# A change to a kernel

A Trainium2 kernel in raw Bass. Each change is traced through the code before it is run; then its result is given, and at the end why.

## The inputs

From the reference program:

~~~python
kernel_name = 'mk_seq_preln_d1_jaxref_r4_d938a2'
_drawn_inputs = setup_inputs
def setup_inputs(seed: int=0):
    np.random.seed(seed)
    _w = jnp.asarray
    def _L0_attn_setup():
        import jax, jax.numpy as jnp
        import numpy as np
        H = 1024
        D = H // 4
        key = jax.random.key(seed)
        k1, k2, k3, k4, k5 = jax.random.split(key, 5)
        x = jax.random.normal(k1, (4, 1024, H), dtype=jnp.float32)
        s_in = 1.0 / np.sqrt(H)
        Wqkv = jax.random.normal(k2, (H, 3 * D), dtype=jnp.float32) * s_in
        bqkv = jax.random.normal(k3, (3 * D,), dtype=jnp.float32) * 0.01
        Wo = jax.random.normal(k4, (D, H), dtype=jnp.float32) * (1.0 / np.sqrt(D))
        bo = jax.random.normal(k5, (H,), dtype=jnp.float32) * 0.01
        return {'x': x, 'Wqkv': Wqkv, 'bqkv': bqkv, 'Wo': Wo, 'bo': bo}
    _L0_attn_in = _L0_attn_setup()
    def _L0_ffn_setup():
        import jax, jax.numpy as jnp
        import numpy as np
        HID, INT, LAT, NE, K = (1024, 2048, 512, 8, 2)
        LN_EPS = 1e-05
        def _layernorm(x, gamma, beta):
            mu = jnp.mean(x, axis=-1, keepdims=True)
            var = jnp.var(x, axis=-1, keepdims=True)
            return (x - mu) * jax.lax.rsqrt(var + LN_EPS) * gamma + beta
        key = jax.random.key(seed)
        ks = jax.random.split(key, 8)
        s = lambda d: 1.0 / np.sqrt(d)
        return {'hidden_states': jax.random.normal(ks[0], (4, 512, HID), jnp.float32), 'gate_w': jax.random.normal(ks[1], (HID, NE), jnp.float32) * s(HID), 'up_w': jax.random.normal(ks[2], (HID, INT), jnp.float32) * s(HID), 'down_w': jax.random.normal(ks[3], (INT, HID), jnp.float32) * s(INT), 'fc1_w': jax.random.normal(ks[4], (HID, LAT), jnp.float32) * s(HID), 'fc2_w': jax.random.normal(ks[5], (LAT, HID), jnp.float32) * s(LAT), 'expert_w': jax.random.normal(ks[6], (LAT, LAT), jnp.float32), 'ln_gamma': jnp.ones((HID,), jnp.float32), 'ln_beta': jnp.zeros((HID,), jnp.float32)}
    _L0_ffn_in = _L0_ffn_setup()
    _d = {'L0_attn_x': _L0_attn_in['x'], 'L0_attn_Wqkv': _L0_attn_in['Wqkv'], 'L0_attn_bqkv': _L0_attn_in['bqkv'], 'L0_attn_Wo': _L0_attn_in['Wo'], 'L0_attn_bo': _L0_attn_in['bo'], 'L0_ffn_gate_w': _L0_ffn_in['gate_w'], 'L0_ffn_up_w': _L0_ffn_in['up_w'], 'L0_ffn_down_w': _L0_ffn_in['down_w'], 'L0_ffn_fc1_w': _L0_ffn_in['fc1_w'], 'L0_ffn_fc2_w': _L0_ffn_in['fc2_w'], 'L0_ffn_expert_w': _L0_ffn_in['expert_w'], 'L0_ffn_ln_gamma': _L0_ffn_in['ln_gamma'], 'L0_ffn_ln_beta': _L0_ffn_in['ln_beta']}
    _x0 = _d['L0_attn_x']
    _d['L0_attn_x'] = jax.random.normal(jax.random.fold_in(jax.random.key(seed), 1), (2, 2048, 1024), dtype=_x0.dtype)
    del _x0
    return _d
def setup_inputs(seed=0):
    import zlib
    import numpy as np
    out = dict(_drawn_inputs(seed))
    spreads = {'L0_ffn_ln_gamma': (1.0, 0.2), 'L0_ffn_ln_beta': (0.0, 0.1)}
    factors = {'L0_attn_bqkv': 4.043, 'L0_attn_bo': 5.323}
    for name, (base, spread) in spreads.items():
        noise = np.random.default_rng([zlib.crc32(name.encode()), seed]).standard_normal(out[name].shape)
        drawn = base * np.exp(spread * noise) if base else spread * noise
        out[name] = jnp.asarray(drawn.astype(out[name].dtype))
    for name, factor in factors.items():
        out[name] = (out[name] * factor).astype(out[name].dtype)
    return out
~~~

## The kernel

This version passes the check below. Parts that the changes do not touch are left out, as marked.

~~~python
from contextlib import ExitStack
import concourse.bass as bass
from concourse import mybir
ALU = mybir.AluOpType
ACT = mybir.ActivationFunctionType
AX = mybir.AxisListType
F32 = mybir.dt.float32
F32R = mybir.dt.float32r
I32 = mybir.dt.int32
H = 1024
S = 2048
NB = 2
# ... lines 13 to 16 left out
NBK = 4
# ... lines 18 to 22 left out
class Event:
    def __init__(self, sem, keys, by=1, parts=1):
        self.sem, self.by, self.parts, self.n = sem, by, parts, 0
        self.keys = list(keys)
        self.at = {k: by * parts * (i + 1) for i, k in enumerate(self.keys)}
# ... lines 28 to 31 left out
    def up(self, key):
        assert self.keys[self.n // self.parts] == key, (key, self.keys[self.n // self.parts])
        self.n += 1
        return self.sem, self.by
# ... lines 36 to 38 left out
    def up(self):
        self.n += 1
        return self.sem, 1
# ... lines 42 to 45 left out
        self.eng, self.met = eng, {}
    def wait_ge(self, sem, value):
        if self.met.get(id(sem), 0) < value:
            self.met[id(sem)] = value
            self.eng.wait_ge(sem, value)
# ... lines 51 to 77 left out
def layer(nc, x, wqkv, bqkv, wo, bo, gate, upw, down0, down1, expt, fc2, gamma, beta, quad_c,
          x1d, x2d, qd, kd, vd, e2d, ups, downs, out):
    ctx = ExitStack()
    with ctx:
        def sem(name):
            return ctx.enter_context(nc.semaphore(name))
        def ev(name, keys, by=1, parts=1):
            return Event(sem(name), keys, by, parts)
        def dma(name, keys, parts=1):
            return Event(sem(name), keys, 16, parts)
        def sb(name, shape, kb, dt=F32):
            return nc.alloc_sbuf_tensor_at(name, shape, dt, offset=BASE + int(kb * KB))
# ... lines 90 to 108 left out
        rst2 = sb("rst2", [128, 8], 220.3125)
        tmp2 = sb("tmp2", [128, 8], 220.34375)
        nm2 = sb("nm2", [128, 8], 220.75)
# ... lines 112 to 134 left out
        stageA = [sb(f"sta{i}", [128, 1024], kb) for i, kb in enumerate((128, 132, 212, 136, 140))]
        pb = [sb(f"pb{i}", [128, 4, 256], kb) for i, kb in enumerate((128, 132, 136, 140, 188))]
        pt = [[sb(f"pt{b}{p}", [128, 16, 256], 64 + 32 * b + 16 * p, F32R) for p in range(2)] for b in range(2)]
        prob = sb("prob", [128, 2048], 128)
        qs = [sb("q0", [128, 2, 2, 256], 136, F32R), sb("q1", [128, 2, 2, 256], 140, F32R)]
        woh = sb("woh", [128, 2, 1024], 144, F32R)
        wol = sb("wol", [128, 2, 1024], 152, F32R)
        aT = [sb("ath", [128, 2, 256], 160, F32R), sb("atl", [128, 2, 256], 162, F32R)]
# ... lines 143 to 156 stand in the diff
        def xbuf(name, kb):
            return [sb(name + p, [128, 4, 512], kb + d, F32R) for p, d in (("h", 0), ("l", 8))]
        xopA, xopB, xopC = xbuf("xopA", 112), xbuf("xopB", 192), xbuf("xopC", 164)
        xop_first = {(0, 1): xbuf("xop01", 16), (0, 2): xbuf("xop02", 64)}
        xop_next = {1: xbuf("xop1", 92), 2: xbuf("xop2", 72)}
# ... lines 162 to 166 left out
        wring = [pair(f"wr{i}", kb) for i, kb in enumerate((180, 184, 128))]
# ... lines 168 to 190 left out
        GS = range(32)
        PAIRS = range(16)
        QUARTERS = range(4)
        TURN = {K: [K + 3] for K in range(LAST - 3)}
        for i, s in enumerate((41, 43, 45, 47, 49, 51, 53, 58, 59, 60)):
            TURN.setdefault(LAST - 60 + s, []).append(LAST + i)
        WSEQ = [0, 1, 2] + [k for K in sorted(TURN) for k in TURN[K]]
        WAT = {K: i for i, K in enumerate(WSEQ)}
# ... lines 199 to 223 left out
        p_s = ev("p_s", [(g, kb) for g in GS for kb in QUARTERS])
# ... lines 225 to 239 left out
        a_exp = ev("a_exp", [(g, kb) for g in GS for kb in QUARTERS])
        a_pt = ev("a_pt", [(g, u) for g in GS for u in QUARTERS])
# ... lines 242 to 265 left out
        v_mx = ev("v_mx", [(g, kb) for g in GS for kb in QUARTERS])
        v_nm = ev("v_nm", GS)
        v_tp = ev("v_tp", [(g, kb) for g in GS for kb in QUARTERS])
        v_sum = ev("v_sum", GS)
        v_rinv = ev("v_rinv", GS)
        v_stt = ev("v_stt", [(C, u) for C in PAIRS for u in QUARTERS])
# ... lines 272 to 306 left out
        g_xadd = ev("g_xadd", GS, 1, 2)
        g_pt = ev("g_pt", [(g, u) for g in GS for u in QUARTERS if (g, u) not in PT_DVE])
        g_x2 = ev("g_x2", GS)
# ... lines 310 to 318 left out
        d_cst = dma("d_cst", [0], 2)
        d_xh = dma("d_xh", [0], 4)
        d_xi = [dma(f"d_xi{i}", [c for c in range(8) if c % 2 == i], 4) for i in range(2)]
        d_st = [dma(f"d_st{i}", STG[i::5]) for i in range(5)]
        d_e2 = dma("d_e2", range(4), 2)
        d_pb = [dma(f"d_pb{b}", [k for i in range(b, 40, 5) for k in ([(i, 0), (i, 1)] if i >= 20 else [(i, 1)])])
                for b in range(5)]
        d_ps = [dma(f"d_ps{b}", range(b, 40, 5)) for b in range(5)]
        d_ksp = dma("d_ksp", range(4), 2)
        d_vsp = dma("d_vsp", range(4), 2)
        d_qsp = dma("d_qsp", range(8), 2)
# ... lines 330 to 342 stand in the diff
        d_gb = dma("d_gb", [0, 1])
        d_xr = [dma(f"d_xr{t}", range(NBK)) for t in range(8)]
        d_out = [dma(f"d_out{t}", list(range(NBK - 1)) + [(NBK - 1, hh) for hh in range(2 if t < 4 else 1)])
                 for t in range(8)]
        def stg_lo(k):
# ... lines 348 to 352 left out
        def pt_lo(g, u):
            return v_pt[g, u] if (g, u) in v_pt else g_pt[g, u]
# ... lines 355 to 376 left out
        def pe_slot(K):
            n, k = divmod(K, PER)
# ... lines 379 to 383 left out
            return a_exp[g, kb]
        def tok(g):
            return 2048 * ORDER[g // 16] + 128 * (g % 16)
        def rows(n, u):
            return 2048 * ORDER[n // 2] + 1024 * (n % 2) + 512 * u
# ... lines 389 to 401 stand in the diff
        x_sums = {"T3": ((0, 1), (1, 1), (0, 1), ALU.subtract), "T2": ((0, 0), (0, 1), (0, 0), ALU.add),
                  "T4": ((1, 0), (0, 0), (1, 0), ALU.subtract), "T1": ((0, 0), (1, 1), (0, 0), ALU.subtract)}
        h_of = {1: "11", 2: "12", 6: "11", 3: "12", 7: "11", 4: "22", 5: "21"}
        h_sums = {"S1": ("21", "21", "22", ALU.add), "S2": ("11", "21", "11", ALU.subtract),
                  "S4": ("12", "12", "11", ALU.subtract), "S3": ("11", "22", "11", ALU.subtract)}
# ... lines 407 to 420 left out
        def stg_parts(k):
# ... lines 422 to 428 left out
            cols = slice(256 * part, 256 * part + 256)
            return (wh[:, 4 * half:4 * half + 4, cols], wl[:, 4 * half:4 * half + 4, cols],
# ... lines 431 to 462 left out
        def _(eng):
# ... lines 464 to 477 left out
            def prep_load(i):
                b, (c, half) = i % 5, divmod(i, 2)
                cols = slice(256 * half, 256 * half + 256)
# ... lines 481 to 484 left out
                if c < 10:
                    eng.dma_start(pb[b][:, :, :], upw[c][:, :, cols]).then_inc(*d_pb[b].up((i, 1)))
                    return
                c -= 10
                eng.dma_start(pb[b][:, 0:2, :], down0[c][:, :, cols]).then_inc(*d_pb[b].up((i, 0)))
                if c >= 6:
                    w.wait_ge(*d_e2[3])
                eng.dma_start(pb[b][:, 2:4, :], (down1[c] if c < 6 else e2d[c - 6])[:, :, cols]
                              ).then_inc(*d_pb[b].up((i, 1)))
            def prep_store(i):
                b, (c, half) = i % 5, divmod(i, 2)
# ... lines 496 to 498 left out
            def prep(c, slot):
                for n in PREP[c, slot]:
                    i, k = divmod(n, 3)
# ... lines 502 to 515 left out
            def shuffle(g):
                for h in (g - 1, g - 2):
                    if h >= 0 and land(h) is land(g):
                        w.wait_ge(*pt_lo(h, 2))
                        w.wait_ge(*pt_lo(h, 3))
                if g == 0:
                    w.wait_ge(*slab_lo(7, 4))
                    w.wait_ge(*slab_lo(7, 5))
                    w.wait_ge(*stg_lo(("w", 2, 0)))
                n = 16 // halves(g)
                for h in range(halves(g)):
# ... lines 527 to 534 stand in the diff
                    if C == 0:
                        w.wait_ge(*d_qsp[7])
                        w.wait_ge(*slab_lo(7, 7))
                        w.wait_ge(*slab_lo(7, 6))
                    else:
                        w.wait_ge(*v_stt[C - 1, 2 * i + 1])
                    eng.dma_start(xt[i][:, :], xf[tok(g):tok(g) + 128, :]).then_inc(*d_x[i].up(g))
            def store1(C):
                for i in range(2):
                    g = 2 * C + i
                    w.wait_ge(*v_stt[C, 2 * i + 1])
                    eng.dma_start(x1d[tok(g):tok(g) + 128, :], x1t[i][:, :]).then_inc(*d_x1[i].up(g))
# ... lines 547 to 553 stand in the diff
                    eng.dma_start(kT[p][:, kb, :, :].rearrange("p d c -> p (d c)").bitcast(F32),
                                  kd[p, kb]).then_inc(*d_kl[kb].up(0))
            def load_v(d):
                w.wait_ge(*p_pv[7, d])
                for p in range(2):
# ... lines 559 to 572 left out
            for c in range(8):
                b, kb = divmod(c, 4)
# ... lines 575 to 600 left out
                for t in range(4):
                    prep(c, 8 + t)
                    if c == 7 and t <= 1:
                        shuffle(t)
# ... lines 605 to 609 left out
            def fetch(i):
# ... lines 611 to 613 left out
                n, k = divmod(K, PER)
# ... lines 615 to 625 left out
                w.wait_ge(*pt_lo(30, 3))
# ... lines 627 to 629 left out
            def load_x2(n, u, part, parts=1):
                for k in range(part, part + parts):
                    g = 8 * n + 4 * u + k
                    w.wait_ge(*d_x2[g % 2][g])
                load_cut(x2_of(n, u), d_in[u], (n, part + parts - 1), x2d[rows(n, u):rows(n, u) + 512, :],
                         4 * part, 4 * (part + parts))
            w.wait_ge(*p_s[1, 3])
# ... lines 637 to 665 stand in the diff
                    for k in range(3):
                        fetch(k)
                if C == 16:
                    fetch(3)
                if C >= 2:
# ... lines 671 to 684 left out
            for n in range(NBK):
                fin = n == NBK - 1
                for s in range(70):
                    turnover(PER * n + s)
                    if n == 0:
                        if s in (0, 2, 4, 6):
                            for u in range(4):
                                w.wait_ge(*v_stt[15, u])
                            w.wait_ge(*pt_lo(31, 2))
                            w.wait_ge(*pt_lo(31, 3))
                            load_x2(0, 1, s // 2)
# ... lines 696 to 704 left out
                    else:
                        t, step = divmod(s - 9, 4)
# ... lines 707 to 712 left out
                for s in range(70):
                    if not (fin and s >= 63):
                        turnover(PER * n + 70 + s)
                    if not fin:
                        if s < 4:
                            w.wait_ge(*p_up[n, 69])
                            load_x2(n + 1, 0, s)
                        if 39 <= s < 43:
                            w.wait_ge(*v_t2[n + 1, 0, 7])
                            load_x2(n + 1, 1, s - 39)
                        if s in (40, 45):
# ... lines 724 to 726 left out
                            else:
                                w.wait_ge(*p_up[0, 59])
                                for i in range(2):
                                    w.wait_ge(*d_x1[i][30 + i])
                                    w.wait_ge(*d_x2[i][30 + i])
# ... lines 732 to 747 left out
            def store_half(t, hh, done):
                r, cols = rows(n, 0) + 128 * t, slice(512 * hh, 512 * hh + 512)
                w.wait_ge(*done)
                eng.dma_start(of[r:r + 128, cols], xrl[t][:, cols]).then_inc(*d_out[t].up((n, hh)))
# ... lines 752 to 763 left out
        def _(eng):
# ... lines 765 to 789 left out
                for i in range(35, 40):
                    w.wait_ge(*d_ps[i % 5][i])
                for kb in range(4):
                    eng.activation(prob[:, 512 * kb:512 * kb + 512], ps[:, kb, :], ACT.Exp, bias=nm[:, 0:1],
                                   scale=1.0 / 16, accum_out=rs[:, kb:kb + 1]).then_inc(*a_exp.up((g, kb)))
# ... lines 795 to 807 stand in the diff
                w.wait_ge(*p_pv[C, d])
                if C:
                    w.wait_ge(*p_wo[C - 1, 3])
                w.wait_ge(*d_qsp[7])
                eng.copy(hi, src).then_inc(*a_at.up((C, d)))
            def w_hi(K):
# ... lines 814 to 821 stand in the diff
                    w.wait_ge(*p_up[NBK - 1, 69])
                else:
                    w.wait_ge(*hop_at(NBK - 1, 5, 9))
                eng.copy(hi, src).then_inc(*a_w.up(K))
            def x_hi(n, p, j):
# ... lines 827 to 912 left out
            for C in range(1, 16):
                even, odd = 2 * C, 2 * C + 1
                if C == 8:
# ... lines 916 to 918 left out
                    exps(odd)
                else:
# ... lines 921 to 926 left out
                    exps(odd)
# ... lines 928 to 931 left out
            w.wait_ge(*p_s[31, 3])
# ... lines 933 to 939 left out
            for n in range(NBK):
                fin = n == NBK - 1
                for s in range(70):
# ... lines 943 to 956 left out
                    if s in (19, 21, 23, 25):
                        if n:
                            w.wait_ge(*p_dn[n - 1, 69, 3])
                        else:
                            for i in range(2):
                                w.wait_ge(*d_x2[i][30 + i])
# ... lines 963 to 1036 left out
        def _(eng):
# ... lines 1038 to 1045 left out
            def rsqrt(step, v, y, t, last, done):
# ... lines 1047 to 1050 left out
                if step == 1:
                    return chain(eng.tensor_scalar(y.bitcast(I32), t.bitcast(I32), -1, 0x5F3759DF, ALU.mult, ALU.add))
                if step % 3 == 2:
                    return chain(eng.tensor_tensor(t, y, y, ALU.mult))
                if step % 3 == 0:
                    return chain(eng.scalar_tensor_tensor(t, t, -0.5, v, ALU.mult, ALU.mult))
                ins = eng.scalar_tensor_tensor(y, t, 1.5, y, ALU.add, ALU.mult)
# ... lines 1058 to 1071 left out
            def diff1(c):
# ... lines 1073 to 1078 left out
                last = chain(eng.tensor_scalar(nmean1[:, :], pv[:, :, 0], -1.0, None, ALU.mult))
# ... lines 1080 to 1083 left out
                eng.tensor_tensor(dm1[:, :], dm1[:, :], dm1[:, :], ALU.mult).then_inc(*v_dm.up(c))
# ... lines 1085 to 1090 left out
            def norm1(c, gs):
                w.wait_ge(*v_rst[c])
                for g in gs:
                    xg = XI[c % 2][:, g, :]
                    ins = eng.tensor_scalar(xg, xg, nmean1[:, g:g + 1], rst1[:, g:g + 1], ALU.add, ALU.mult)
# ... lines 1096 to 1109 left out
            def prep(c, slot):
                for n in PREP[c, slot]:
                    i, k = divmod(n, 3)
# ... lines 1113 to 1132 left out
            def row_max(g, kb):
                w.wait_ge(*p_s[g, kb])
# ... lines 1135 to 1137 left out
            def neg_max(g):
                w.wait_ge(*v_mx[g, 3])
                if g:
                    w.wait_ge(*a_exp[g - 1, 3])
                last = chain(eng.reduce_max(nm[:, 4:5], mx[:, 0:4], AX.X))
                w.wait_ge(*last)
# ... lines 1144 to 1153 stand in the diff
                w.wait_ge(*a_exp[g, 3])
                eng.reduce_sum(rs[:, 4:5], rs[:, 0:4], AX.X).then_inc(*v_sum.up(g))
                w.wait_ge(*v_sum[g])
                if g >= 8:
                    w.wait_ge(*v_stt[g // 2 - 4, 2 * (g % 2) + 1])
                eng.reciprocal(rinv[:, g % 8:g % 8 + 1], rs[:, 4:5]).then_inc(*v_rinv.up(g))
            def pt_low(g, u):
                low(pt_parts(g, u), a_pt[g, u], v_pt.up((g, u)))
            def at_low(C, d):
                low(at_parts(d), a_at[C, d], v_at.up((C, d)))
            def residual(C, u):
                i, hh = divmod(u, 2)
                g, cols = 2 * C + i, slice(512 * hh, 512 * hh + 512)
                w.wait_ge(*p_wo[C, u])
                w.wait_ge(*g_xadd[g])
                w.wait_ge(*v_rinv[g])
                if g >= 2:
                    w.wait_ge(*d_x1[i][g - 2])
# ... lines 1172 to 1177 stand in the diff
            def ln2(C, *steps):
                for step in steps:
                    if step < 2:
                        w.wait_ge(*v_st2[C, 3])
                        ln2_last[0] = chain(eng.bn_aggr(mv2[:, step, :],
                                                        st2[:, step, :, :].rearrange("p a b -> p (a b)")))
                    elif step == 2:
                        w.wait_ge(*ln2_last[0])
                        if C:
                            w.wait_ge(*g_x2[2 * C - 1])
                        chain(eng.tensor_scalar(nm2[:, 0:2], mv2[:, :, 0], -1.0, None, ALU.mult))
                    elif step == 3:
                        ln2_last[0] = chain(eng.tensor_scalar(var2[:, 0:2], mv2[:, :, 1], EPS, None, ALU.add))
                    else:
                        ln2_last[0] = rsqrt(step - 4, var2[:, 0:2], rst2[:, 0:2], tmp2[:, 0:2], ln2_last[0],
                                            v_rs2.up(C) if step == 14 else None)
            def turn2(n, u, j):
                w.wait_ge(*d_in[u][n, 3])
# ... lines 1196 to 1199 left out
            def x_add(n, name, i):
                o, a, b, op = x_sums[name]
                js = slice(2 * i, 2 * i + 2)
# ... lines 1203 to 1220 left out
            def top2(n, u, *steps):
                for step in steps:
# ... lines 1223 to 1234 left out
                    elif step == 6:
                        w.wait_ge(*top_last[0])
                        top_last[0] = chain(eng.tensor_scalar(sx[:, :, :], s1g[:, :].unsqueeze(2)
                                                              .to_broadcast([128, 16, 32]), 4.0, None, ALU.mult))
# ... lines 1239 to 1242 left out
            def up_evac(n, s):
                p, c = UP[s // 10], s % 10
                src = ps[:, up_bank(n, s), :]
                h = {q: hq[q][:, c, :] for q in hq}
                w.wait_ge(*p_up[n, s])
# ... lines 1248 to 1255 stand in the diff
                        eng.scalar_tensor_tensor(h["11"], h["11"], 0.0, h["11"], ALU.max, ALU.mult
                                                 ).then_inc(*v_hf.up((n, "11", c)))
                elif p == 6:
                    w.wait_ge(*a_e[n, c])
                    eng.tensor_tensor(h["12"], h["12"], src, ALU.add).then_inc(*v_up.up((n, 6, c)))
# ... lines 1261 to 1266 left out
                elif p == 5:
# ... lines 1268 to 1270 left out
                    if n == 0:
                        w.wait_ge(*d_x2[0][28])
                    eng.tensor_tensor(h["22"], h["12"], src, ALU.add).then_inc(*v_up.up((n, 5, c)))
                    if c < 6:
                        w.wait_ge(*v_up[n, 5, c, "21"])
                        eng.scalar_tensor_tensor(h["21"], h["21"], 0.0, h["21"], ALU.max, ALU.mult
                                                 ).then_inc(*v_hf.up((n, "21", c)))
                    else:
                        w.wait_ge(*v_up[n, 5, c])
                        w.wait_ge(*v_sbc[n, 1])
                        eng.tensor_tensor(h["22"], h["22"], sbc[:, 1, :], ALU.mult).then_inc(*v_hf.up((n, "22", c)))
                elif p == 4:
# ... lines 1283 to 1285 left out
                    if c < 6:
                        eng.scalar_tensor_tensor(h["12"], h["12"], 0.0, h["12"], ALU.max, ALU.mult
                                                 ).then_inc(*v_hf.up((n, "12", c)))
                    else:
                        w.wait_ge(*v_sbc[n, 0])
                        eng.tensor_tensor(h["12"], h["12"], sbc[:, 0, :], ALU.mult).then_inc(*v_hf.up((n, "12", c)))
# ... lines 1292 to 1353 left out
            def means3(n, ts):
                tt = slice(ts[0], ts[-1] + 1)
# ... lines 1356 to 1360 left out
                chain(eng.tensor_scalar(nm3[:, tt], mv3[:, tt, 0], -1.0, None, ALU.mult))
                eng.tensor_scalar(var3[:, tt], mv3[:, tt, 1], EPS, None, ALU.add).then_inc(*v_mean.up(n))
                rs3_last[0] = v_mean[n]
            def root3(t0, t1, done, *steps):
                tt = slice(t0, t1)
# ... lines 1366 to 1369 left out
            def scale3(n, t):
                for hh in range(2):
# ... lines 1372 to 1374 left out
                    scaled_at[t, hh] = chain(eng.scalar_tensor_tensor(o, o, mv3[:, t, 0:1],
                                                                      gam[:, 512 * hh:512 * hh + 512],
                                                                      ALU.subtract, ALU.mult))
            def finish3(n, t, buf):
                for hh in range(2):
                    cols = slice(512 * hh, 512 * hh + 512)
                    w.wait_ge(*scaled_at[t, hh])
                    w.wait_ge(*g_xb[n, t])
                    ins = eng.scalar_tensor_tensor(buf[:, cols], o_of(n, t, hh), rst3[:, t:t + 1], buf[:, cols],
                                                   ALU.mult, ALU.add)
                    if hh:
                        ins.then_inc(*v_fin.up((n, t)))
            def tail(n, s):
# ... lines 1388 to 1397 left out
                elif s < 41:
                    t, step = divmod(s - 9, 4)
# ... lines 1400 to 1420 left out
            for c in range(8):
                for j in range(8):
# ... lines 1423 to 1453 left out
                    if c == 1 and j == 5:
                        w.wait_ge(*d_gate[0])
                        eng.tensor_tensor(gst[:, 1, 0:4, :], gst[:, 0, 0:4, :], gst[:, 0, 4:8, :], ALU.add)
                        eng.tensor_scalar(gst[:, 1, 4:8, :], gst[:, 0, 0:4, :], -1.0, None, ALU.mult
# ... lines 1458 to 1467 left out
                for t in range(4):
# ... lines 1469 to 1482 left out
                    if c == 7 and t <= 1:
                        for kb in range(4):
                            row_max(t, kb)
                        neg_max(t)
# ... lines 1487 to 1494 stand in the diff
                neg_max(g)
            def turns(g):
# ... lines 1497 to 1538 stand in the diff
                    w_low(PER * n + s)
                    if s >= 10:
# ... lines 1541 to 1546 stand in the diff
                        if s in (10, 11):
                            w.wait_ge(*p_up[0, 9])
                            for j in range(4):
                                turn2(0, 1, 4 * s - 40 + j)
                        if s in (12, 13):
# ... lines 1552 to 1630 left out
            def means(*ts):
                tt = slice(ts[0], ts[-1] + 1)
# ... lines 1633 to 1637 left out
                eng.tensor_scalar(nm3[:, tt], mv3[:, tt, 0], -1.0, None, ALU.mult).then_inc(*v_last.up(("mean", ts[-1])))
                rs3_last[0] = chain(eng.tensor_scalar(var3[:, tt], mv3[:, tt, 1], EPS, None, ALU.add))
            def scaled(t, mean):
# ... lines 1641 to 1643 left out
                return chain(eng.scalar_tensor_tensor(z, z, nm3[:, t:t + 1], gam[:, 0:512], ALU.add, ALU.mult))
            def final(t, hh, ready, rst):
                z, cols, buf = o_of(n, t, hh), slice(512 * hh, 512 * hh + 512), xrl[t]
# ... lines 1647 to 1649 left out
                eng.scalar_tensor_tensor(buf[:, cols], z, rst3[:, t:t + 1], buf[:, cols], ALU.mult, ALU.add
# ... lines 1651 to 1677 left out
        def _(eng):
# ... lines 1679 to 1687 left out
            def prep(c, slot):
                for n in PREP[c, slot]:
                    i, k = divmod(n, 3)
# ... lines 1691 to 1710 left out
            def pt_low(g, *us):
                for u in us:
                    low(pt_parts(g, u), a_pt[g, u], g_pt.up((g, u)))
            def norm2(C, i):
                g = 2 * C + i
                w.wait_ge(*v_rs2[C])
# ... lines 1717 to 1725 stand in the diff
                    w.wait_ge(*d_x[i][2 * C + i])
                    w.wait_ge(*v_bob[0])
                    for hh in range(2):
                        cols = slice(512 * hh, 512 * hh + 512)
                        eng.tensor_tensor(xt[i][:, cols], xt[i][:, cols], bob[:, cols], ALU.add
                                          ).then_inc(*g_xadd.up(2 * C + i))
# ... lines 1732 to 1755 left out
            def add_beta(n, t, buf):
                w.wait_ge(*d_xr[t][n])
                w.wait_ge(*d_gb[1])
                for hh in range(2):
                    cols = slice(512 * hh, 512 * hh + 512)
                    ins = eng.tensor_tensor(buf[:, cols], buf[:, cols], bet[:, cols], ALU.add)
# ... lines 1762 to 1765 left out
            for g in (1, 5, 9, 13):
                ins = eng.tensor_scalar(XI[0][:, g, :], XI[0][:, g, :], nmean1[:, g:g + 1], rst1[:, g:g + 1],
                                        ALU.add, ALU.mult)
# ... lines 1769 to 1784 left out
            pt_low(0, 0, 2)
            for C in range(1, 16):
                even, odd = 2 * C, 2 * C + 1
                if C in (1, 8):
                    pt_low(even - 1, 1, 3)
                else:
                    pt_low(even - 1, *range(4))
                if C == 1:
# ... lines 1793 to 1804 stand in the diff
            xadd(15)
            norm2(14, 0)
            norm2(14, 1)
            w_low(1)
            w_low(2)
            for n in range(NBK):
                fin = n == NBK - 1
                for s in range(70):
                    turnover(PER * n + s)
                    if n == 0:
                        if 5 <= s < 9:
                            x_low(0, 2, s - 5)
                        if s in (3, 4):
                            norm2(15, s - 3)
# ... lines 1819 to 1824 left out
                        if s in (36, 37):
# ... lines 1826 to 1831 left out
                            js = slice(2 * i, 2 * i + 2)
# ... lines 1833 to 1836 left out
                    else:
                        t, step = divmod(s - 12, 4)
                        if step == 0 and 1 <= t < 7:
                            add_beta(n - 1, t + 1, xr[(t + 1) % 2])
                for s in range(63 if fin else 70):
# ... lines 1842 to 1850 left out
                    else:
# ... lines 1852 to 1856 left out
                        if s == 60:
                            for t in (6, 7):
                                for hh in range(2):
                                    z = o_of(n, t, hh)
                                    w.wait_ge(*a_mid[t, hh])
                                    eng.tensor_tensor(z, z, gam[:, 512 * hh:512 * hh + 512], ALU.mult
                                                      ).then_inc(*g_mid.up((t, hh)))
                        if s == 62:
                            for t in (6, 7):
                                for hh in range(2):
                                    cols, buf = slice(512 * hh, 512 * hh + 512), xrl[t]
                                    w.wait_ge(*a_fin[t, hh])
                                    w.wait_ge(*g_xb[n, t])
                                    eng.tensor_tensor(buf[:, cols], o_of(n, t, hh), buf[:, cols], ALU.add
                                                      ).then_inc(*g_fin.up((t, hh)))
            n = NBK - 1
            def scaled(t, hh):
# ... lines 1874 to 1876 left out
                eng.tensor_tensor(z, z, gam[:, 512 * hh:512 * hh + 512], ALU.mult).then_inc(*g_mid.up((t, hh)))
            def final(t, hh):
                cols, buf = slice(512 * hh, 512 * hh + 512), xrl[t]
                w.wait_ge(*a_fin[t, hh])
                w.wait_ge(*g_xb[n, t])
                eng.tensor_tensor(buf[:, cols], o_of(n, t, hh), buf[:, cols], ALU.add).then_inc(*g_fin.up((t, hh)))
# ... lines 1883 to 1891 left out
        def _(eng):
# ... lines 1893 to 1897 left out
            def e2_part(k, lt, hh):
                rws, cls = slice(128 * lt, 128 * lt + 128), slice(512 * hh, 512 * hh + 512)
# ... lines 1900 to 1937 left out
            def s_unit(g, kb):
                C, i = divmod(g, 2)
# ... lines 1940 to 1946 left out
                q, cols = qs[C % 2], slice(128 * i, 128 * i + 128)
                for d in range(2):
                    ins = mm3(ps[:, kb, :], q[:, 0, d, cols], q[:, 1, d, cols], kT[0][:, kb, d, :], kT[1][:, kb, d, :],
                              d == 0, d == 1)
                ins.then_inc(*p_s.up((g, kb)))
            for c in range(8):
                for j in range(8):
                    w.wait_ge(*slab_lo(c, j))
                    for ct in range(4):
# ... lines 1956 to 1960 left out
                        cols = slice(256 + 128 * ct, 384 + 128 * ct)
                        ins = mm3(ps[:, ct, :], wh[:, j, cols], wl[:, j, cols], xh[:, j, :], xl[:, j, :], j == 0, j == 7)
# ... lines 1963 to 1968 left out
                for t in range(4):
# ... lines 1970 to 1975 left out
                    for j in range(8):
                        w.wait_ge(*stg_lo(("w", 0, j // 4)))
                        rws = slice(128 * t, 128 * t + 128)
# ... lines 1979 to 1996 left out
            def pv(C, d):
                src = pt[C % 2]
                if C == 0:
                    w.wait_ge(*v_bob[0])
# ... lines 2001 to 2007 stand in the diff
                        w.wait_ge(*pt_lo(2 * C + i, u))
                    for k in range(4 * u, 4 * u + 4):
                        ins = mm3(ps[:, 6 + d, 0:256], vv[0][:, d, k, :], vv[1][:, d, k, :], src[0][:, k, :],
                                  src[1][:, k, :], k == 0, k == 15)
                ins.then_inc(*p_pv.up((C, d)))
            freed = {4: v_v[7, 2], 5: v_v[7, 3]}
            def wo_half(C, u, d):
                i, hh = divmod(u, 2)
# ... lines 2016 to 2018 left out
                rws, cols = slice(128 * i, 128 * i + 128), slice(512 * hh, 512 * hh + 512)
                ins = mm3(ps[:, wo_bank(C, u), :], aT[0][:, d, rws], aT[1][:, d, rws], woh[:, d, cols], wol[:, d, cols],
# ... lines 2021 to 2023 left out
            def wo_free(C, u):
# ... lines 2025 to 2027 left out
                elif bank in (4, 5):
                    w.wait_ge(*freed[bank])
                    freed[bank] = v_stt[C, u]
                else:
                    w.wait_ge(*v_at[C, bank - 6])
            def wo_unit(C, u):
                if u == 0:
                    wo_free(C, 0)
                    wo_free(C, 1)
                    for d in range(2):
                        for v in range(2):
                            wo_half(C, v, d)
                if u >= 2:
                    wo_free(C, u)
                    for d in range(2):
                        wo_half(C, u, d)
            def up_mm(n, s):
# ... lines 2045 to 2050 left out
                elif n == 0:
                    w.wait_ge(*(a_exp[31, s] if s < 2 else v_stt[14, s] if s < 4 else v_stt[15, (0, 1, 3)[s - 4]]))
# ... lines 2053 to 2063 left out
            def outputs(C):
                for u in range(4):
                    wo_unit(C, u)
            for C in range(1, 16):
                even, odd = 2 * C, 2 * C + 1
                if C == 8:
                    outputs(C - 2)
                    scores(even)
                    pv(C - 1, 0)
                    scores(odd)
                else:
                    scores(even)
                    if C >= 2:
                        outputs(C - 2)
                    scores(odd)
                    pv(C - 1, 0)
                pv(C - 1, 1)
# ... lines 2081 to 2089 stand in the diff
                    for j in range(4):
                        w.wait_ge(*x_lo(n, 7, j))
                    w.wait_ge(*v_m8[n, 0])
                else:
                    w.wait_ge(*v_t2[n, 0, 7])
                    w.wait_ge(*(v_o[n - 1, 4, "o21", 3] if n else v_stt[15, 2]))
                for k, src in enumerate((xq[1, 1], xq[0, 1]) if u else (xq[0, 0], xq[1, 0])):
# ... lines 2097 to 2113 left out
            def down_mm(n, s, ts):
                i, c = divmod(s, 10)
# ... lines 2116 to 2119 left out
                for t in ts:
                    if c == 0:
                        w.wait_ge(*down_freed(n, i, t))
                    tk = slice(128 * t, 128 * t + 128)
# ... lines 2124 to 2139 left out
def kernel(**inputs):
# ... lines 2141 to 2150 left out
    up = interleave(_np.concatenate([v["L0_ffn_up_w"], v["L0_ffn_fc1_w"]], axis=1))
# ... lines 2152 to 2175 left out
    for name, shape in (("x1d", (4096, 1024)), ("x2d", (4096, 1024)), ("qd", (16, 128, 2, 2, 256)),
# ... lines 2177 to 2183 left out
~~~

## The check

Each version is built for the chip and then run in the instruction-level simulator with its race detector on. The run must end, and the outputs must be finite and agree with the reference within bounds. A version can fail by a data race, a semaphore race, a deadlock, NaN or inf, wrong values, a read of memory that it has not written, or a refusal by the build. The simulator fills memory that was never written with NaN and refuses most reads of bytes that still belong to an earlier tile. The race detector takes semaphore waits and drains, with what follows from them, as order. Queue order serves between TensorE's matmuls and transposes, except in the row-tile case below; on another engine it does not order a compute instruction's write after an earlier compute instruction's read, whatever the distance. It also counts as data races, when nothing orders them, two engines on one PSUM bank and 32-partition quadrant, reads included; two matmuls from different row tiles of one tiling mode into one bank and quadrant; and two Pool instructions in which different Q7 cores both read or both write the same 16 partitions, the cores being counted from each operand's start partition. A wait on an engine's compute instruction covers its earlier compute instructions. Most reads of SBUF or PSUM bytes last written under another tensor's name are refused, padding included.

## Change 1, to the kernel above

~~~diff
--- before.py
+++ after.py
@@ -143,14 +143,12 @@
         xt = [sb("x0", [128, 1024], 164), sb("x1", [128, 1024], 168)]
         x1t = [sb("x10", [128, 1024], 172), sb("x11", [128, 1024], 176)]
         pturn = sb("pturn", [128, 2048], 180)
+        pturn31 = sb("pturn31", [128, 2048], 0)
         pland = [sb("pland0", [128, 2048], 208), sb("pland1", [128, 2048], 200), sb("pland2", [128, 2048], 136)]
         x2t = [sb("x20", [128, 1024], 192), sb("x21", [128, 1024], 196)]
-        x2c = sb("x2c", [128, 16, 256], 96)
         x2e = [sb("x2e0", [128, 1024], 80), sb("x2e1", [128, 1024], 92)]
-        x2n = {13: [x2c[:, 0:8, 128:256], x2c[:, 8:16, 128:256]]}
-        for C in range(16):
-            if C != 13:
-                x2n[C] = [t[:, :] for t in (x2t if C < 13 else x2e if C == 14 else xt)]
+        x2k = [sb("x2k0", [128, 1024], 8), sb("x2k1", [128, 1024], 12)]
+        x2n = [x2t] * 13 + [x2k, x2e, xt]
         bob = sb("bob", [128, 1024], 188)
         wos = sb("wos", [128, 2, 1024], 192)
         xq = {(a, u): sb(f"xq{a}{u}", [128, 4, 512], 16 * u + 8 * a) for a in range(2) for u in range(2)}
@@ -330,13 +328,13 @@
         d_q = [dma(f"d_q{i}", range(i, 16, 2)) for i in range(2)]
         d_bo = dma("d_bo", [0])
         d_wo = dma("d_wo", [0])
-        d_sh = [dma(f"d_sh{h}", [g for g in GS if h == 0 or g in (1, 15, 17, 31)], 4) for h in range(2)]
+        d_sh = [dma(f"d_sh{h}", ks, 4) for h, ks in enumerate((range(31), (1, 17), (31,)))]
         d_kl = [dma(f"d_kl{kb}", [0], 2) for kb in range(4)]
         d_vl = [dma(f"d_vl{d}", [0], 2) for d in range(2)]
         d_x = [dma(f"d_x{i}", range(i, 32, 2)) for i in range(2)]
         d_x1 = [dma(f"d_x1{i}", range(i, 32, 2)) for i in range(2)]
         d_x2 = [dma(f"d_x2{i}", range(i, 32, 2)) for i in range(2)]
-        d_in = [dma(f"d_in{u}", [(0, 3)] * (u == 0) + [(n, k) for n in range(1 - u, NBK) for k in range(4)], 4)
+        d_in = [dma(f"d_in{u}", [(0, 1), (0, 3)] * (u == 0) + [(n, k) for n in range(1 - u, NBK) for k in range(4)], 4)
                 for u in range(2)]
         d_sf = [dma(f"d_sf{i}", WSEQ[i::3]) for i in range(3)]
         d_gate = dma("d_gate", [0])
@@ -389,13 +387,13 @@
         def land(g):
             return pland[g % 2 if g < 31 else 2]
         def halves(g):
-            return 2 if g in (1, 15, 17, 31) else 1
-        def cut(C, a):
-            return a.rearrange("p (k c) -> p k c", c=128) if C == 13 else a
+            return 2 if g in (1, 17) else 1
+        def turned(g):
+            return pturn if g < 31 else pturn31
         def wo_bank(C, u):
             if C == 14:
                 return (4, 5, 2, 3)[u]
-            return ((4, 5, 7, 6) if C == 15 else (6, 4, 5, 7))[u]
+            return ((4, 5, 7, 6) if C == 15 else (6, 7, 4, 5) if C in (5, 13) else (6, 4, 5, 7))[u]
         def x2_of(n, u):
             return (XI[0], xib)[u] if n == 0 else xia
         x_at = {1: (0, 0), 2: (1, 0), 6: (0, 0), 3: (1, 1), 7: (0, 1), 5: (0, 0), 4: (1, 0)}
@@ -527,8 +525,8 @@
                     w.wait_ge(*v_tp[g, 4 * (h + 1) // halves(g) - 1])
                     for i in range(4):
                         eng.dma_start(land(g)[:, 512 * i + 32 * n * h:512 * i + 32 * n * (h + 1)],
-                                      pturn[32 * i:32 * i + 32, :].rearrange("p (k s) -> p k s", k=4)
-                                      [:, :, 32 * n * h:32 * n * (h + 1)]).then_inc(*d_sh[h].up(g))
+                                      turned(g)[32 * i:32 * i + 32, :].rearrange("p (k s) -> p k s", k=4)
+                                      [:, :, 32 * n * h:32 * n * (h + 1)]).then_inc(*d_sh[2 if g == 31 else h].up(g))
             def xload(C):
                 for i in range(2):
                     g = 2 * C + i
@@ -547,7 +545,7 @@
             def store2(C, i):
                 g = 2 * C + i
                 w.wait_ge(*g_x2[g])
-                eng.dma_start(cut(C, x2d[tok(g):tok(g) + 128, :]), x2n[C][i]).then_inc(*d_x2[i].up(g))
+                eng.dma_start(x2d[tok(g):tok(g) + 128, :], x2n[C][i][:, :]).then_inc(*d_x2[i].up(g))
             def load_k(kb):
                 w.wait_ge(*p_s[15, kb])
                 for p in range(2):
@@ -637,29 +635,30 @@
             qload(2)
             for C in range(1, 17):
                 even, odd = 2 * C, 2 * C + 1
+                if C == 15:
+                    for i in range(2):
+                        w.wait_ge(*d_x2[i][24 + i])
+                    load_x2(0, 0, 0, 2)
                 if C not in (8, 16):
                     shuffle(even)
                 if C == 7:
-                    for kb in range(3):
+                    for kb in range(4):
                         load_k(kb)
+                if C == 15:
+                    w.wait_ge(*pt_lo(29, 3))
+                    load_x2(0, 0, 2, 2)
+                    shuffle(odd)
                 if C >= 2:
                     store1(C - 2)
                 xload(C - 1)
                 if C == 8:
                     shuffle(even)
                     load_v(0)
-                if C == 15:
-                    w.wait_ge(*pt_lo(29, 3))
-                    for i in range(2):
-                        w.wait_ge(*d_x2[i][24 + i])
-                    load_x2(0, 0, 0, 4)
                 if C <= 13:
                     w.wait_ge(*p_s[odd, 3])
                     qload(C + 2)
-                if C < 16:
+                if C < 15:
                     shuffle(odd)
-                if C == 7:
-                    load_k(3)
                 if C == 8:
                     load_v(1)
                 if C == 15:
@@ -795,13 +794,10 @@
             def pt_hi(g):
                 for u in range(4):
                     hi, _, src = pt_parts(g, u)
-                    w.wait_ge(*d_sh[u // 2 if halves(g) == 2 else 0][g])
+                    w.wait_ge(*d_sh[2 if g == 31 else u // 2 if halves(g) == 2 else 0][g])
                     if g >= 4:
                         w.wait_ge(*p_pv[g // 2 - 2, 1])
                     w.wait_ge(*p_v[7, 3, 7])
-                    if g == 31:
-                        w.wait_ge(*d_x2[0][26])
-                        w.wait_ge(*d_x2[1][27])
                     eng.copy(hi, src).then_inc(*a_pt.up((g, u)))
             def at_hi(C, d):
                 hi, _, src = at_parts(d)
@@ -814,8 +810,7 @@
                 hi, _, src = w_parts(K)
                 w.wait_ge(*d_sf[WAT[K] % 3][K])
                 if K < 3:
-                    for h in range(2):
-                        w.wait_ge(*d_sh[h][31])
+                    w.wait_ge(*d_sh[2][31])
                 elif K < LAST:
                     w.wait_ge(*pe_slot(K - 3))
                 elif K < LAST + 7:
@@ -1144,10 +1139,12 @@
                 eng.tensor_scalar(nm[:, 0:1], nm[:, 4:5], -1.0 / 16, None, ALU.mult).then_inc(*v_nm.up(g))
             def turn_p(g, kb):
                 w.wait_ge(*a_exp[g, kb])
-                if g:
+                if g == 31:
+                    w.wait_ge(*p_s[31, 3])
+                elif g:
                     for h in range(halves(g - 1)):
                         w.wait_ge(*d_sh[h][g - 1])
-                eng.transpose(pturn[:, :].rearrange("p (k s b) -> p s k b", k=4, b=32)[:, 4 * kb:4 * kb + 4],
+                eng.transpose(turned(g)[:, :].rearrange("p (k s b) -> p s k b", k=4, b=32)[:, 4 * kb:4 * kb + 4],
                               prob[:, 512 * kb:512 * kb + 512].rearrange("q (s a k) -> q s k a", k=4, a=32)
                               ).then_inc(*v_tp.up((g, kb)))
             def sums(g):
@@ -1172,6 +1169,9 @@
                     w.wait_ge(*g_x2[g - 2])
                 eng.scalar_tensor_tensor(x1t[i][:, cols], ps[:, wo_bank(C, u), :], rinv[:, g % 8:g % 8 + 1],
                                          xt[i][:, cols], ALU.mult, ALU.add).then_inc(*v_stt.up((C, u)))
+            def moments(C, u):
+                i, hh = divmod(u, 2)
+                cols = slice(512 * hh, 512 * hh + 512)
                 w.wait_ge(*v_stt[C, u])
                 eng.bn_stats(st2[:, i, hh, :], x1t[i][:, cols]).then_inc(*v_st2.up((C, u)))
             ln2_last = [None]
@@ -1248,8 +1248,7 @@
                 if p == 2:
                     w.wait_ge(*a_e[n, c])
                     if n == 0:
-                        for g in (26, 27, 29):
-                            w.wait_ge(*d_x2[g % 2][g])
+                        w.wait_ge(*d_x2[1][29])
                     eng.tensor_tensor(h["11"], h["12"], src, ALU.add).then_inc(*v_up.up((n, 2, c)))
                     if n:
                         w.wait_ge(*v_up[n, 2, c])
@@ -1487,8 +1486,6 @@
                         for kb in range(4):
                             turn_p(t, kb)
                         sums(t)
-            for u in (1, 3):
-                pt_low(0, u)
             def maxima(g):
                 for kb in range(4):
                     row_max(g, kb)
@@ -1497,42 +1494,77 @@
                 for kb in range(4):
                     turn_p(g, kb)
                 sums(g)
-            for C in range(1, 16):
+            def residuals(C):
+                for u in range(4):
+                    residual(C, u)
+                    moments(C, u)
+            maxima(2)
+            for u in (1, 3):
+                pt_low(0, u)
+            for u in (0, 2):
+                pt_low(1, u)
+            turns(2)
+            maxima(3)
+            turns(3)
+            at_low(0, 0)
+            at_low(0, 1)
+            for C in range(2, 16):
                 even, odd = 2 * C, 2 * C + 1
                 if C == 8:
                     pt_low(15, 0)
                     pt_low(15, 2)
-                    for u in range(4):
-                        residual(C - 2, u)
+                    residuals(C - 2)
                 maxima(even)
-                if C == 1:
-                    pt_low(1, 0)
-                    pt_low(1, 2)
                 turns(even)
-                if C >= 2 and C != 8:
-                    for u in range(4):
-                        residual(C - 2, u)
                 if C == 8:
                     at_low(C - 1, 0)
-                maxima(odd)
-                if C >= 2:
+                    maxima(odd)
                     ln2(C - 2, *range(15))
-                turns(odd)
-                if C != 8:
+                    turns(odd)
+                    at_low(C - 1, 1)
+                elif C == 7:
+                    residual(C - 2, 0)
+                    residual(C - 2, 1)
+                    maxima(odd)
+                    for u in (0, 1):
+                        moments(C - 2, u)
+                    for u in (2, 3):
+                        residual(C - 2, u)
+                        moments(C - 2, u)
                     at_low(C - 1, 0)
-                at_low(C - 1, 1)
-            w.wait_ge(*p_s[31, 3])
+                    turns(odd)
+                    at_low(C - 1, 1)
+                    ln2(C - 2, *range(15))
+                elif C == 15:
+                    residual(C - 2, 0)
+                    residual(C - 2, 1)
+                    maxima(odd)
+                    for u in (0, 1):
+                        moments(C - 2, u)
+                    turns(odd)
+                    at_low(C - 1, 0)
+                    for u in (2, 3):
+                        residual(C - 2, u)
+                        moments(C - 2, u)
+                    at_low(C - 1, 1)
+                    ln2(C - 2, *range(15))
+                else:
+                    residuals(C - 2)
+                    maxima(odd)
+                    ln2(C - 2, *range(15))
+                    turns(odd)
+                    at_low(C - 1, 0)
+                    at_low(C - 1, 1)
+            for u in (0, 2):
+                pt_low(31, u)
+            w.wait_ge(*d_sh[2][31])
             for j in range(4):
                 turn2(0, 0, j)
-            for u in (0, 2):
-                pt_low(31, u)
-            for u in range(4):
-                residual(14, u)
+            residuals(14)
             ln2(14, *range(15))
             at_low(15, 0)
             at_low(15, 1)
-            for u in range(4):
-                residual(15, u)
+            residuals(15)
             for n in range(NBK):
                 fin = n == NBK - 1
                 for s in range(70):
@@ -1541,6 +1573,8 @@
                         up_evac(n, s)
                     if n == 0:
                         if 5 <= s < 9:
+                            for i in range(2):
+                                w.wait_ge(*d_x2[i][26 + i])
                             turn2(0, 0, s - 1)
                         if s < 4:
                             ln2(15, *range(4 * s, min(4 * s + 4, 15)))
@@ -1717,9 +1751,11 @@
                 w.wait_ge(*v_stt[C, 2 * i + 1])
                 if g >= 2:
                     w.wait_ge(*d_x2[i][g - 2])
+                if C == 13:
+                    w.wait_ge(*p_s[31, 3])
                 if C == 14:
                     w.wait_ge(*p_pv[14, 1])
-                eng.tensor_scalar(x2n[C][i], cut(C, x1t[i][:, :]), nm2[:, i:i + 1], rst2[:, i:i + 1], ALU.add, ALU.mult
+                eng.tensor_scalar(x2n[C][i][:, :], x1t[i][:, :], nm2[:, i:i + 1], rst2[:, i:i + 1], ALU.add, ALU.mult
                                   ).then_inc(*g_x2.up(g))
             def xadd(C):
                 for i in range(2):
@@ -1793,12 +1829,19 @@
                     w.wait_ge(*a_wo[0])
                     eng.tensor_tensor(wol[:, :, :], wos[:, :, :], woh[:, :, :].bitcast(F32), ALU.subtract
                                       ).then_inc(*g_wo.up(0))
-                if C >= 2:
+                if C >= 2 and C not in (7, 15):
                     norm2(C - 2, 0)
                     norm2(C - 2, 1)
                 pt_low(even, *range(4))
-                xadd(C - 1)
+                if C == 7:
+                    norm2(C - 2, 0)
+                    norm2(C - 2, 1)
+                if C < 15:
+                    xadd(C - 1)
             pt_low(31, 1, 3)
+            norm2(13, 0)
+            norm2(13, 1)
+            xadd(14)
             for j in range(4):
                 x_low(0, 1, j)
             w_low(0)
@@ -2001,7 +2044,7 @@
                 elif C == 15:
                     w.wait_ge(*v_at[C - 1, d])
                 else:
-                    w.wait_ge(*v_stt[C - 1, 3 * d])
+                    w.wait_ge(*v_stt[C - 1, d if C in (6, 14) else 3 * d])
                 w.wait_ge(*(v_v[7, 3] if C < 8 else d_vl[d][0]))
                 for u in range(4):
                     for i in range(2):
@@ -2081,9 +2124,8 @@
             outputs(14)
             pv(15, 0)
             pv(15, 1)
+            outputs(15)
             up_mm(0, 0)
-            for u in range(4):
-                wo_unit(15, u)
             def gate_shares(n, u):
                 w.wait_ge(*v_g[0])
                 if u:
~~~

### Trace

**Step 1. Hunks in order.**
- Buffers: `pturn31` [128,2048] at 0 KB, `x2k0`/`x2k1` at 8 and 12 KB, `x2c` dropped; `x2n` becomes a list.
- `d_sh` gets a third semaphore for g=31; `d_in[0]` gains key (0,1).
- `halves` loses 15 and 31; `turned` is new; `wo_bank` for C=5, 13 becomes (6,7,4,5).
- `shuffle` and `store2` follow the new buffers.
- Sync loop: at C=15 the x2 load is split and `shuffle(31)` moves earlier; `load_k(3)` moves earlier.
- `pt_hi` and `w_hi`: g=31 waits changed. `turn_p(31)` waits `p_s[31,3]`.
- `residual` is split into `residual` and `moments`; `up_evac` drops the waits for 26 and 27.
- DVE loop reordered for C=1, 7, 15; `turn2(0,0,4..7)` waits for stores 26 and 27.
- Pool: `norm2(13)` waits `p_s[31,3]`; `norm2(5)`, `norm2(13)` and `xadd(14)` are later.
- PE: `pv` waits changed for C=6, 14; `outputs(15)` runs before `up_mm(0,0)`.

**Step 2. Who holds 0 to 16 KB?** The kT declaration is left out. Previously DVE waited `p_s[31,3]` and then wrote `xq` at 0 KB, which fits kT lying there. `turn_p(31)` writes 0..8 KB after `p_s[31,3]`, and `norm2(13)` writes 8..16 KB after the same event. Both follow the last score matmul. `pturn31` is filled by four transposes, kb 0..3, and `shuffle(31)` waits `v_tp[31, 4*1//1-1 = 3]`, so its source is written in full.

**Step 3. Next users of those bytes.** `xq[0,0]` is 0..8 KB and `xq[1,0]` is 8..16 KB. `turn2(0,0,0..3)` comes after `w.wait_ge(*d_sh[2][31])`, the completion of the four DMAs reading `pturn31`. `turn2(0,0,4..7)` comes after `d_x2[i][26 + i]`, the stores reading `x2k`. The body of `turn2` is left out. Its first four calls feed product 1, whose operand is (0,0), which fits j//4 choosing the half.

**Step 4. Dropping the `d_sh[0][30]` wait from `turn_p(31)`.** Does anything overwrite `pturn` too early? `wring` 0 and 1 lie at 180 and 184 KB. Of the `d_sh` semaphores `w_hi(0)` waits only `d_sh[2][31]`, but ACT already waited `d_sh[0][30]` in `pt_hi(30)`. `wring` 2, over `prob` at 128 KB, needs `v_tp[31,3]`, and `shuffle(31)` carries that. Separate semaphores keep shuffles 30 and 31 from filling one count: `range(31)`, `(1, 17)` and `(31,)` each have four parts. g=15 now has one half, and `turn_p(16)` and `pt_hi(15)` both take `d_sh[0]`.

**Step 5. `pland2` at 136..144 KB over `qs`.** `shuffle(31)` writes it after `v_tp[31,3]`, itself after `p_s[31,3]`. All q readers are finished.

**Step 6. Split load.** XI's address is left out. A chunk is 512×1024 floats, 16 KB per partition, and its old waits (stores 24 and 25, `pt_lo(29,3)`) name exactly `x2t` at 192..200 and `pland1` at 200..208. Parts 0 and 1 are 8 KB over `x2t`, waiting for stores 24 and 25. Parts 2 and 3 are over `pland1`, after `pt_lo(29,3)`. Keys (0,1) and (0,3) take four increments each; the only printed wait is for (0,3), value 128, which needs all eight DMAs. The DRAM rows are covered by `d_x2` for g=0..3.

**Step 7. Banks.** `wo(5)`: u0 bank 6, u1 bank 7, freed by `v_at[5,0]` and `v_at[5,1]`; u2 bank 4 and u3 bank 5 wait `freed`. `pv(6,d)` waits `v_stt[5,d]`, the reader of bank 6+d. The same holds for 13 and 14. `freed[4]` becomes `v_stt[13,2]` for `wo(14,0)`. `wo(15)` takes 4, 5 from `v_stt[14,0]` and `v_stt[14,1]`, and 7, 6 from `v_at[15]`. `pv(15)` waits `v_at[14,d]`. Banks 6 and 7 had their `wo(13)` readers before `pv(14)`. No conflict appears.

**Step 8. Is there a cycle at C=7?** DVE: residual(5,0), residual(5,1), maxima(15), residual(5,2), residual(5,3), at_low(6,0), turns(15), at_low(6,1), ln2(5). PE: scores(14), outputs(5), scores(15), pv(6). `pv(6)` needs `v_stt[5,0]`, `v_stt[5,1]` and probabilities 12 and 13, which Pool lowers before `pt_low(14)`. `turns(15)` needs only shuffle 14. `norm2(5)` waits for `ln2(5)`, and DVE needs it first in `residual(6)`. `load_k(3)` waits `p_s[15,3]`, which needs no later sync DMA. ACT's order around `at_hi` is partly left out; the printed dependences do not close a ring.

**Step 9. C=15.** Sync issues shuffle 30, the load and shuffle 31 before `store1(13)` and `xload(14)`. `v_tp[31,3]` needs `residual(13,0)` and `residual(13,1)`, which use loads and stores of the previous iteration. Pool lowers 31, then runs `norm2(13)` after `ln2(13)`, then `xadd(14)`. `residuals(14)` follows `ln2(13)` on DVE, so both can precede it. Store 13 needs `g_x2[26]`, which needs shuffle 31, already issued. `norm2(14)` then needs store 13, whose line is left out. It waits for nothing from `norm2(14)`.

**Step 10. `moments` split.** Can `st2` or `x1t` be overwritten while read? Each `moments` waits `v_stt[C,u]`, and ln2 waits `v_st2[C,3]` and its own `bn_aggr`. `residual(14)` therefore comes after a wait covering the `x1t` reads. Event orders (C,u) stay 0,1,2,3. `rst2` is guarded by `g_x2[2C-1]`.

**Step 11. Removed waits for 26 and 27.** `x2c` at 96..112 KB no longer exists, so `pt_hi(31)` needs only `p_pv[13,1]`. `up_evac` still waits for store 29, over `x2e1` at 92 KB, and store 28 is waited for in p=5. `norm2(15)` indexes `xt` properly.

**Step 12. Prologue and PE tail.** `maxima(2)` before `pt_low(0)` needs only scores and exps. `v_pt` order stays (0,1), (0,3), (1,0), (1,2). `outputs(15)` needs `at_low(15)`, which precedes any up evacuation on DVE. An ACT use of `p_up[0,0]` before `at_hi(15)` would hang, but no printed line has one.

**Step 13. Weighing.** The riskiest new access is the reuse of 0..16 KB. `p_s[31,3]` closes its start, and `d_sh[2][31]` with the stores of 26 and 27 closes its end. Residual risk lies in the unseen ACT order and left-out addresses. The forecast is a pass.

Verdict before the run: it passes the check (chance of passing: 83 in 100).

### Result

The version passed the check. It also gave the right result on a Trainium2 chip.

## Why change 1 passed

A near version failed with a semaphore race:

~~~text
SemaphoreRace: Activation (I-3176) waits for semaphore $215 d_sh0 >= 1984, which can be met by SP (I-957) (incremented it to 1936), SP (I-958) (incremented it to 1952), SP (I-959) (incremented it to 1968), SP (I-960) (incremented it to 1984) and also by SP (I-959) (incremented it to 1968), SP (I-960) (incremented it to 1984), SP (I-967) (incremented it to 2000), SP (I-968) (incremented it to 2016): on hardware the wait may pass after either.
~~~

From that version to this one:

~~~diff
--- before.py
+++ after.py
@@ -329,5 +329,5 @@
         d_bo = dma("d_bo", [0])
         d_wo = dma("d_wo", [0])
-        d_sh = [dma(f"d_sh{h}", [g for g in GS if h == 0 or g in (1, 17)], 4) for h in range(2)]
+        d_sh = [dma(f"d_sh{h}", ks, 4) for h, ks in enumerate((range(31), (1, 17), (31,)))]
         d_kl = [dma(f"d_kl{kb}", [0], 2) for kb in range(4)]
         d_vl = [dma(f"d_vl{d}", [0], 2) for d in range(2)]
@@ -527,5 +527,5 @@
                         eng.dma_start(land(g)[:, 512 * i + 32 * n * h:512 * i + 32 * n * (h + 1)],
                                       turned(g)[32 * i:32 * i + 32, :].rearrange("p (k s) -> p k s", k=4)
-                                      [:, :, 32 * n * h:32 * n * (h + 1)]).then_inc(*d_sh[h].up(g))
+                                      [:, :, 32 * n * h:32 * n * (h + 1)]).then_inc(*d_sh[2 if g == 31 else h].up(g))
             def xload(C):
                 for i in range(2):
@@ -795,5 +795,5 @@
                 for u in range(4):
                     hi, _, src = pt_parts(g, u)
-                    w.wait_ge(*d_sh[u // 2 if halves(g) == 2 else 0][g])
+                    w.wait_ge(*d_sh[2 if g == 31 else u // 2 if halves(g) == 2 else 0][g])
                     if g >= 4:
                         w.wait_ge(*p_pv[g // 2 - 2, 1])
@@ -811,5 +811,5 @@
                 w.wait_ge(*d_sf[WAT[K] % 3][K])
                 if K < 3:
-                    w.wait_ge(*d_sh[0][31])
+                    w.wait_ge(*d_sh[2][31])
                 elif K < LAST:
                     w.wait_ge(*pe_slot(K - 3))
@@ -1558,5 +1558,5 @@
             for u in (0, 2):
                 pt_low(31, u)
-            w.wait_ge(*d_sh[0][31])
+            w.wait_ge(*d_sh[2][31])
             for j in range(4):
                 turn2(0, 0, j)
~~~

The change gives g=31 its own source, `pturn31`. `turn_p(31)` therefore no longer waits for `d_sh[h][30]`; it waits `p_s[31, 3]`. In the kernel before the change that dropped wait put shuffle 31, which follows transposes of `turn_p(31)`, after all four DMAs of shuffle 30. Now both shuffles can be in flight together.

The near version kept one semaphore for both. Key 30 stands for 64 × 31 = 1984. The message shows Activation's wait for `d_sh0 >= 1984` met by I-957 to I-960 (1936 to 1984), or by I-959, I-960, I-967 and I-968 (up to 2016). By value and engine the wait is likely `pt_hi(30)`, and I-967 and I-968 belong to shuffle 31. The wait could pass with part of `pland0` not landed.

This version keeps them apart with `enumerate((range(31), (1, 17), (31,)))` and `d_sh[2 if g == 31 else h].up(g)`, and moves the waits in `pt_hi`, `w_hi` and before `turn2(0, 0, j)` to the third semaphore. For g up to 30, `turn_p` still waits for the previous shuffle.

The message states the race. The DMA skill page states the same rule: two DMAs in flight on one semaphore can meet a wait early, so each in-flight slot needs its own.

The trace in hindsight. The forecast was right, and step 4 decided it: "Separate semaphores keep shuffles 30 and 31 from filling one count".

Step 8, "needs only shuffle 14", is false: `turn_p(15)` also waits `a_exp[g, kb]`. Step 9, "Sync issues shuffle 30, the load and shuffle 31", is false: `load_x2(0, 0, 0, 2)` is issued before `shuffle(even)`. Step 11, "needs only `p_pv[13,1]`", is false: `pt_hi(31)` also waits `d_sh[2][31]` and `p_v[7, 3, 7]`.

Steps 2, 3 and 6 rested on left-out addresses or bodies, and steps 8, 9 and 12 on left-out engine order. The pass settles these for the simulator. The chip result was right as well.

To carry over. When a change gives a DMA its own source buffer and drops the wait on the previous DMA's semaphore, check whether both still increment one semaphore. That wait may have been what kept a smaller count from being met by the later DMA.
